# A change to a kernel

A Trainium2 kernel in raw Bass. Each change is traced through the code before it is run; then its result is given, and at the end why.

## The inputs

The reference program's inputs, by name, type and shape:

~~~text
x: float32 [16, 128, 128]
cond_256: float32 [16, 32]
fside_BxS_0: float32 [16, 128]
L0_cond_norm_w: float32 [128, 32]
L0_cond_up_w: float32 [1024, 128]
L0_cond_down_w: float32 [128, 512]
L1_cond_W_t1: float32 [128, 32]
L1_cond_b_t1: float32 [128]
L1_cond_W_t2: float32 [128, 128]
L1_cond_b_t2: float32 [128]
L1_cond_W_c: float32 [768, 128]
L1_cond_b_c: float32 [768]
L1_cond_W_qkv: float32 [384, 128]
L1_cond_b_qkv: float32 [384]
L1_cond_W_o: float32 [128, 128]
L1_cond_b_o: float32 [128]
L1_cond_W_f1: float32 [512, 128]
L1_cond_b_f1: float32 [512]
L1_cond_W_f2: float32 [128, 512]
L1_cond_b_f2: float32 [128]
L2_cond_weight: float32 [128]
L2_cond_bias: float32 [128]
L2_cond_lin_w: float32 [128, 32]
L2_cond_lin_b: float32 [128]
L3_cond_Wd: float32 [128, 128]
L3_cond_bd: float32 [128]
L3_cond_Wu: float32 [128, 128]
L3_cond_bu: float32 [128]
L3_cond_Wdd: float32 [16384, 32]
L3_cond_bdd: float32 [16384]
L3_cond_Wdu: float32 [16384, 32]
L3_cond_bdu: float32 [16384]
~~~

## The kernel

This version passes the check below. Parts that the changes do not touch are left out, as marked.

~~~python
from contextlib import ExitStack
import concourse.bass as bass
from concourse import mybir
ALU = mybir.AluOpType
ACT = mybir.ActivationFunctionType
F32 = mybir.dt.float32
BF16 = mybir.dt.bfloat16
F16 = mybir.dt.float16
AX_X = mybir.AxisListType.X
B = 16
P = 128
D = 128
FF = 512
NF = FF // D
CD = 32
NH = 16
DH = D // NH
GROUP = 4
FAST = (8, 4)
DEEP = (8, 4)
AHEAD_B = 2
AHEAD_C = 1
WIDE = (8, 4)
ROW = 64
NCH = NH // 2
NPROD = 6
NROW = NPROD * DH
NROWM = NROW + 3
HB = NH // 2
VW = DH + 2
VN = 128
VPAD = -(-VN // VW) - 1
QD = 32 // 8
ROUND16 = 1536.0
ROUND32 = 12582912.0
SM_SCALE = float(DH) ** -0.5
UP, QKV, WO, WF1, WF2 = 0, 1024, 1408, 1536, 2048
WC, WT2, WD, WU, BDD, BDU, VEC = 2560, 3328, 3456, 3584, 3712, 3840, 3968
NW = 4096
DW_BANK = (3, 4, 7, 5, 4, 5, 6, 5)
TURN_STEP = (0, 1, 3, 4, 7)
TURN_BANK = (7, 6, 6, 7, 7)
TURN_COL = (3072, 2560, 1024, 1536, 2048)
PARTS_B = (slice(0, 4), slice(4, B))
PARTS_C = (slice(0, 8), slice(8, B))
R_FSIDE, R_BT1, R_BT2, R_BC, R_BO, R_BF1, R_BF2, R_L2W, R_L2B, R_LINB, R_BD, NVEC = (
    0, 16, 17, 18, 24, 25, 29, 30, 31, 32, 33, 34)
G1, B1, G2, B2, A1, A2 = range(6)
def build_program(nc, t_in, out):
    ctx = ExitStack()
    with ctx:
        def sb(name, shape, dt=F32):
            return ctx.enter_context(nc.sbuf_tensor(name, shape, dt))
        def sem(name):
            return ctx.enter_context(nc.semaphore(name))
        bank = [ctx.enter_context(nc.psum_tensor(f"bank{i}", [P, 512], F32)) for i in range(3)]
        s_banks = ctx.enter_context(nc.psum_tensor("s_banks", [P, 2, 512], F32))
        st_banks = ctx.enter_context(nc.psum_tensor("st_banks", [P, 2, 512], F32))
        bank7 = ctx.enter_context(nc.psum_tensor("bank7", [P, 512], F32))
        bk = [bank[0][:, :], bank[1][:, :], bank[2][:, :], s_banks[:, 0, :], s_banks[:, 1, :],
              st_banks[:, 0, :], st_banks[:, 1, :], bank7[:, :]]
        bk16 = [b.bitcast(F16) for b in bk]
        bkb = [b.bitcast(BF16) for b in bk]
        ident = sb("ident", [P, P])
        ident16 = sb("ident16", [P, P], F16)
        identb = sb("identb", [P, P], BF16)
        ones = sb("ones", [P, P])
        neghalf = sb("neghalf", [P, B])
        nat = sb("nat", [P, NW])
        wt = sb("wt", [P, NW])
        down_nat = sb("down_nat", [P, FF])
        down_q = sb("down_q", [P, FF])
        down_t16 = sb("down_t16", [P, FF], F16)
        down_wT = sb("down_wT", [P, NF, D], F16)
        wmean = sb("wmean", [P, 4])
# ... lines 76 to 92 left out
        wdd_nat = sb("wdd_nat", [P, D * CD])
        wdu_nat = sb("wdu_nat", [P, D * CD])
        wdd_t = sb("wdd_t", [P, D * CD])
# ... lines 96 to 104 left out
        ssq = sb("ssq", [P, 2, B])
        rinv = sb("rinv", [P, B])
# ... lines 107 to 125 left out
        stack = sb("stack", [P, 4, 2, NH, ROW], BF16)
# ... lines 127 to 151 left out
        stack32 = stack[:, :, :, :, :].bitcast(F32)
# ... lines 153 to 167 left out
        def upto(eng, name, n):
            if not isinstance(n, int) or n > 0:
                eng.wait_ge(s[name], n)
        def pipeline(eng, step, lag, first, unroll, begun=0, then=None, ahead=0):
            for t in range(begun, first):
                step(t, t)
            with eng.Fori(0, (B - first) // unroll) as turn:
                for i in range(unroll):
                    step(turn * unroll + (first + i), first + i)
            for t in range(B, B + lag):
                step(t, t)
                if then and t >= B + ahead:
                    then(t - B - ahead, t - B - ahead)
        def at(t, *steps):
            return isinstance(t, int) and t in steps
        def on(t, lo, lag):
            return lo >= lag and not (isinstance(t, int) and t - lag >= B)
        def counted(t):
            return min(t + 1, B) if isinstance(t, int) else t + 1
        def col(ap, t):
            return ap[:, t] if isinstance(t, int) else ap[:, bass.ds(t, 1)]
        def tile(ap, t):
            return ap[:, t, :] if isinstance(t, int) else ap[:, bass.ds(t, 1), :].rearrange("p o d -> p (o d)")
        def pcol(ap, t):
            return ap[:, t:t + 1] if isinstance(t, int) else ap[:, bass.ds(t, 1)]
        def vec(r, n=1):
            return wt[:, VEC + r:VEC + r + n]
        block = ctx.enter_context(nc.Block())
        @block.sync
        def _(sp):
            def rows(a):
                return a.rearrange("(r p) d -> p r d", p=P)
            def nat3(c0, n):
                return nat[:, c0:c0 + n * D].rearrange("p (r d) -> p r d", d=D)
# ... lines 202 to 213 left out
            sp.dma_start(nat[:, WD:WD + D], t_in["L3_cond_Wd"]).then_inc(s["ld_w"], 16)
            sp.dma_start(wdd_nat[:, :], t_in["L3_cond_Wdd"].rearrange("(n d) h -> n (d h)", d=D)).then_inc(s["ld_wdd"], 16)
            vrow = nat[:, VEC:VEC + D]
            sp.dma_start(vrow[R_FSIDE:R_FSIDE + B, :], t_in["fside_BxS_0"]).then_inc(s["ld_vec"], 16)
# ... lines 218 to 231 left out
            for g in range(B // GROUP):
                sp.wait_ge(s["fin_ready"], GROUP * (g + 1))
                sp.dma_start(out_v[:, 4 * g:4 * g + 4, :], x[:, 4 * g:4 * g + 4, :]).then_inc(s["out_written"], 16)
            sp.wait_ge(s["out_written"], 16 * (B // GROUP))
        @block.gpsimd
        def _(pool):
            pool.memset(ident[:, :], 0.0).then_inc(s["const_ready"], 1)
            pool.memset(neghalf[:, :], -0.5).then_inc(s["const_ready"], 1)
            pool.memset(ones[:, :], 1.0).then_inc(s["const_ready"], 1)
            pool.wait_ge(s["const_ready"], 3)
            pool.affine_select(out=ident[:, :], in_=ident[:, :], compare_op=ALU.not_equal, fill=1.0, base=0,
                               pattern=[[-1, P]], channel_multiplier=1).then_inc(s["ident_ready"], 1)
            pool.memset(stack[:, :, :, :, :], 0.0).then_inc(s["stack_ready"], 1)
            pool.memset(hl_blocks[:, :, :, :], 0.0).then_inc(s["stack_ready"], 1)
            pool.wait_ge(s["stack_ready"], 2)
            pool.memset(stack[:, :, 1, :, NROW:NROWM], 1.0).then_inc(s["stack_ready"], 1)
            pool.memset(vaug[:, :, :, :], 1.0).then_inc(s["stack_ready"], 1)
            for g in range(B // GROUP):
                c = slice(GROUP * g, GROUP * (g + 1))
                pool.wait_ge(s["ms_ready"], g + 1)
                pool.tensor_tensor(rinv[:, c], ssq[:, 1, c], neghalf[:, c], ALU.pow).then_inc(s["rinv_ready"], 1)
            def quantise(t, lo):
                if on(t, lo, 2):
                    u = t - 2
                    i = (lo - 2) % 2
                    upto(pool, "hqTp_done", u - 1)
                    pool.wait_ge(s["qs_ready"], u + 1)
                    pool.sem_inc(s["pool_began"], 1)
                    pool.tensor_scalar(hq[:, i, :], hid[:, i, :], qs[:, i:i + 1], ROUND16, ALU.mult, ALU.add
                                       ).then_inc(s["hq_ready"], 1)
            pipeline(pool, quantise, 2, *FAST)
            def attention_norm(n):
                c = PARTS_B[n]
                pool.wait_ge(s["var_ready"], n + 1)
                pool.tensor_tensor(rstd[:, c], vtmp[:, 4, c], neghalf[:, c], ALU.pow).then_inc(s["rstd1_ready"], 1)
                pool.wait_ge(s["rstd1_ready"], n + 1)
                pool.tensor_tensor(shift[:, c], negmean[:, c], rstd[:, c], ALU.mult).then_inc(s["shift_ready"], 1)
            attention_norm(0)
            def duplicate(t, lo):
# ... lines 271 to 278 left out
                    def piece(a, n):
                        return a[:, :, n * w:(n + 1) * w]
                    def twice(a, n):
                        return piece(a, n).unsqueeze(2).broadcast_to([P, NH, 2, w])
# ... lines 283 to 287 left out
            for n, c in enumerate(PARTS_C):
                pool.wait_ge(s["var2_ready"], n + 1)
                pool.tensor_tensor(rstd[:, c], vtmp[:, 4, c], neghalf[:, c], ALU.pow).then_inc(s["rstd2_ready"], 1)
            def adapter(t, lo):
                if on(t, lo, 5):
# ... lines 293 to 296 left out
                    if lo - 5 >= 2:
                        pool.wait_ge(s["up_done"], u - 1)
                    pool.tensor_tensor(wd_now[:, i, :], tile(wd_b, u), wd_base[:, :], ALU.add).then_inc(s["wnow_ready"], 1)
                    pool.tensor_tensor(wu_now[:, i, :], tile(wu_b, u), wu_base[:, :], ALU.add).then_inc(s["wnow_ready"], 1)
                if on(t, lo, 3):
                    i = (lo - 3) % 2
# ... lines 303 to 308 left out
        def _(pe):
            pe.wait_ge(s["ident_ready"], 1)
            def turn(b, c0, n=4, rows=P):
                for j in range(n):
                    mm = pe.transpose(bk[b][:, j * D:j * D + rows], nat[0:rows, c0 + j * D:c0 + (j + 1) * D],
                                      ident[0:rows, 0:rows])
                mm.then_inc(s["natT_done"], 1)
            pe.wait_ge(s["ld_cond"], 16 * 4)
            pe.transpose(bk[3][:, 0:B], cond4[:, :, :].rearrange("b q h -> b (q h)"), ident[0:B, 0:B])
            for j, w in enumerate((wt1_nat, normw_nat, linw_nat)):
                mm = pe.transpose(bk[3][0:CD, (j + 1) * D:(j + 2) * D], w[:, :], ident[:, :])
            mm.then_inc(s["small_done"], 1)
            pe.wait_ge(s["ld_up"], 16)
            turn(0, 0)
            turn(1, 512)
            pe.wait_ge(s["small_ready"], 2)
            for j in (1, 0, 2):
                mm = pe.matmul(bk[4][:, j * B:(j + 1) * B], small[:, j, :], condT[0:CD, :], start=True, stop=True)
            mm.then_inc(s["vec1_done"], 1)
            pe.wait_ge(s["dsum_ready"], 1)
            pe.wait_ge(s["const_ready"], 3)
            pe.matmul(bk[2][:, 0:1], ones[:, :], wmean[:, 0:1], start=True, stop=True).then_inc(s["dtot_done"], 1)
            pe.wait_ge(s["down16_ready"], 1)
            pe.wait_ge(s["ident16_ready"], 2)
            for c in range(NF):
                mm = pe.transpose(bk16[5][:, c * D:(c + 1) * D], down_t16[:, c * D:(c + 1) * D], ident16[:, :])
            mm.then_inc(s["downT_done"], 1)
            pe.wait_ge(s["upT_ready"], 2)
            pe.wait_ge(s["wmean_ready"], 1)
            pe.wait_ge(s["z1_ready"], 1)
            def adapter_weights(n):
                w, k = (wdd_t, wdu_t)[n // 4], n % 4
                blocks = hl_blocks[:, :, :, :].rearrange("p r q b -> p (r q b)")
                for j in range(8):
                    e = min((j + 2) * 64, 512)
                    mm = pe.matmul(bk[DW_BANK[n]][:, j * 64:e], w[:, :].rearrange("p (a l) -> p l a", l=32)[:, 8 * k + j, :],
                                   blocks[:, 0:e - j * 64], start=True, stop=True)
                mm.then_inc(s["dw_done"], 1)
            def mlp_a(t, lo):
                if on(t, lo, 2):
                    u, i = t - 2, (lo - 2) % 2
                    pe.wait_ge(s["hT_ready"], u + 1)
                    if lo - 2 >= 2:
                        pe.wait_ge(s["hid_ready"], u - 1)
                    for j in (1, 0):
                        mm = pe.matmul(bk[(1, 3)[j] + i], hT[:, i, :], wt[:, UP + j * FF:UP + (j + 1) * FF],
                                       start=True, stop=True)
                    mm.then_inc(s["u_done"], 1)
                if on(t, lo, 0):
                    pe.wait_ge(s["h0_ready"], t + 1)
                    upto(pe, "hT_ready", t)
                    pe.transpose(bk[0][:, 0:P], h0[:, lo % 2, :], ident[:, :]).then_inc(s["hTp_done"], 1)
                if on(t, lo, 5):
                    u, i = t - 5, (lo - 5) % 2
                    pe.wait_ge(s["hqT_ready"], u + 1)
                    if lo == 5:
                        pe.wait_ge(s["wts_ready"], 3)
                    upto(pe, "x1_ready", u)
                    for c in range(NF):
                        mm = pe.matmul(bk[6][:, 0:D], hqT[:, i, c * D:(c + 1) * D], down_wT[:, c, :],
                                       start=(c == 0), stop=(c == NF - 1))
                    mm.then_inc(s["y_done"], 1)
                if on(t, lo, 4):
                    u, i = t - 4, (lo - 4) % 2
                    pe.wait_ge(s["hq_ready"], u + 1)
                    if lo == 4:
                        pe.wait_ge(s["downT_ready"], 1)
                    upto(pe, "hqT_ready", u)
                    for c in range(NF):
                        mm = pe.transpose(bk16[5][:, c * D:(c + 1) * D], hq[:, i, c * D:(c + 1) * D], ident16[:, :])
                    mm.then_inc(s["hqTp_done"], 1)
                if at(t, 0):
                    pe.wait_ge(s["ld_w"], 16 * 7)
                if at(t, *TURN_STEP):
                    n = TURN_STEP.index(t)
                    upto(pe, "wts_ready", n - 1)
                    if t == 7:
                        pe.wait_ge(s["z2_ready"], 1)
                        pe.wait_ge(s["wts_ready"], n)
                    turn(TURN_BANK[n], TURN_COL[n])
                if at(t, 2):
                    pe.wait_ge(s["ld_vec"], 16 * 14)
                    pe.wait_ge(s["wts_ready"], 1)
                    turn(7, WC + 1024, 3)
                    pe.transpose(bk[7][:, 3 * D:3 * D + NVEC], nat[0:NVEC, VEC:VEC + D], ident[0:NVEC, 0:NVEC]
                                 ).then_inc(s["natT_done"], 1)
                if at(t, 5):
                    pe.wait_ge(s["vecT_ready"], 2)
                    pe.wait_ge(s["s1_ready"], 1)
                    pe.wait_ge(s["wts_ready"], 4)
                    pe.matmul(bk[7][:, 0:B], wt[:, WT2:WT2 + D], z1[:, 2, :], start=True, stop=True
                              ).then_inc(s["vec2_done"], 1)
                if at(t, B):
                    pe.wait_ge(s["wts_ready"], 5)
                    pe.wait_ge(s["s2_ready"], 1)
                    for j in range(6):
                        mm = pe.matmul(bk[7][:, j * B:(j + 1) * B], wt[:, WC + j * D:WC + (j + 1) * D], z2[:, 2, :],
                                       start=True, stop=True)
                    mm.then_inc(s["cvec_done"], 1)
                if at(t, B + 2):
                    pe.wait_ge(s["hl_ready"], 1)
                    pe.wait_ge(s["wddt_ready"], 1)
                    pe.wait_ge(s["hid_ready"], B)
                if at(t, B + 4):
                    pe.wait_ge(s["cvec_ready"], 1)
                if at(t, B + 2, B + 3, B + 4):
                    adapter_weights(t - B - 2)
            def heads(hf):
                for c in range(4):
                    for j in range(2):
                        yield j, c, 4 * hf + c
            def values(u, slot, hf):
                pe.wait_ge(s["probs_ready"], 2 * u + hf + 1)
                v = vaug[:, slot, :, :].rearrange("p h w -> p (h w)")
                for j, c, ch in heads(hf):
                    w = slice((2 * ch + j) * VW, (2 * ch + j) * VW + VN)
                    mm = pe.matmul(bk[7][:, w], probs[:, hf, j, c, :], v[:, w], start=True, stop=True)
                mm.then_inc(s["pv_done"], 1)
            def rows_of(j, n):
                return slice(ROW * j, ROW * j + n)
            def stacked(b, i, which, done):
                for c in range(NCH):
                    mm = pe.transpose(bkb[b][:, c * P:(c + 1) * P],
                                      stack[:, i, which, 2 * c:2 * c + 2, :].rearrange("p h r -> p (h r)"), identb[:, :])
                mm.then_inc(s[done], 1)
            def plain_scores(u, i, hf):
                upto(pe, "max_ready", 2 * u + hf)
                for j, c, ch in heads(hf):
                    r = rows_of(j, NROW)
                    mm = pe.matmul(s_banks[:, j, c * P:(c + 1) * P], qst[r, ch, :], kst[r, i, ch, :],
                                   start=True, stop=True)
                mm.then_inc(s["s_done"], 1)
            def turned_scores(u, i, hf):
                upto(pe, "probs_ready", 2 * u + hf)
                for j, c, ch in heads(hf):
                    r = rows_of(j, NROWM)
                    mm = pe.matmul(st_banks[:, j, c * P:(c + 1) * P], kst[r, i, ch, :], qst2[r, ch, :],
                                   start=True, stop=True)
                mm.then_inc(s["st_done"], 1)
            def attend(t, lo):
                a, b, c, d = t - 2, t - 3, t - 4, t - 5
                if at(t, 0):
                    pe.wait_ge(s["hT_ready"], B)
                    pe.wait_ge(s["hid_ready"], B)
                if at(t, 3):
                    pe.wait_ge(s["x1_ready"], B)
                if on(t, lo, 2):
                    pe.wait_ge(s["dup_ready"], a + 1)
                    pe.wait_ge(s["qk_ready"], 2 * min(t, B) if isinstance(t, int) else 2 * t)
                    stacked(1, (lo - 2) % 4, 0, "qp_done")
                if on(t, lo, 2):
# ... lines 460 to 469 left out
                if on(t, lo, 3):
                    pe.wait_ge(s["m_ready"], b + 1)
                    pe.wait_ge(s["kst_ready"], min(t - 1, B) if isinstance(t, int) else t - 1)
                    stacked(2, (lo - 3) % 4, 0, "q2_done")
                if at(t, B + 2):
                    pe.wait_ge(s["max_ready"], 2 * B)
                    pe.wait_ge(s["wddt_ready"], 2)
                    adapter_weights(4)
                if at(t, B + 3):
# ... lines 479 to 522 left out
            def mlp_c(t, lo):
# ... lines 524 to 548 left out
                if on(t, lo, 1):
# ... lines 550 to 553 left out
                    for c in range(NF):
                        mm = pe.matmul(bk[1 + i][:, c * P:(c + 1) * P], wt[:, WF1 + c * D:WF1 + (c + 1) * D], h2T[:, i, :],
                                       start=True, stop=True)
                    mm.then_inc(s["f1_done"], 1)
                if on(t, lo, 0):
                    pe.wait_ge(s["xn2_ready"], t + 1)
# ... lines 560 to 581 left out
        def _(act):
            act.dma_start(cond4[:, :, :], t_in["cond_256"].unsqueeze(1).broadcast_to([B, 4, CD])).then_inc(s["ld_cond"], 16)
            act.dma_start(normw_nat[:, :], t_in["L0_cond_norm_w"]).then_inc(s["ld_cond"], 16)
            act.dma_start(wt1_nat[:, :], t_in["L1_cond_W_t1"]).then_inc(s["ld_cond"], 16)
            act.dma_start(linw_nat[:, :], t_in["L2_cond_lin_w"]).then_inc(s["ld_cond"], 16)
            act.wait_ge(s["natT_done"], 2)
            act.copy(wt[:, 512:1024], bk[1]).then_inc(s["upT_ready"], 1)
            act.wait_ge(s["downT_done"], 1)
            act.copy(down_wT[:, :, :].rearrange("p c d -> p (c d)"), bk16[5][:, 0:FF]).then_inc(s["downT_ready"], 1)
            act.wait_ge(s["scale0_ready"], 1)
            def mlp_a(t, lo):
                if on(t, lo, 0):
                    act.wait_ge(s["rinv_ready"], t // GROUP + 1 if isinstance(t, int) else B // GROUP)
                    if lo >= 2:
                        act.wait_ge(s["hTp_done"], t - 1)
                    act.activation(h0[:, lo % 2, :], tile(x, t), ACT.Copy, scale=pcol(rinv, t)).then_inc(s["h0_ready"], 1)
                if on(t, lo, 2):
                    i = (lo - 2) % 2
                    act.wait_ge(s["u_done"], t - 2 + 1)
                    act.activation(gate[:, i, :], bk[3 + i], ACT.Gelu).then_inc(s["gate_ready"], 1)
                if on(t, lo, 0):
                    act.wait_ge(s["hTp_done"], t + 1)
                    act.activation(hT[:, lo % 2, :], bk[0][:, 0:P], ACT.Copy, scale=pcol(scale0, t)).then_inc(s["hT_ready"], 1)
                if on(t, lo, 4):
                    i = (lo - 4) % 2
                    act.wait_ge(s["hqTp_done"], t - 4 + 1)
                    act.activation(hqT[:, i, :], bk16[5][:, 0:FF], ACT.Copy, bias=-ROUND16).then_inc(s["hqT_ready"], 1)
                if at(t, *TURN_STEP):
                    n = TURN_STEP.index(t)
                    act.wait_ge(s["natT_done"], n + 3 + 2 * (n > 1))
                    act.copy(wt[:, TURN_COL[n]:TURN_COL[n] + 512], bk[TURN_BANK[n]]).then_inc(s["wts_ready"], 1)
                if at(t, 2):
                    act.wait_ge(s["natT_done"], 6)
                    act.copy(wt[:, VEC:VEC + NVEC], bk[7][:, 384:384 + NVEC]).then_inc(s["vecT_ready"], 1)
                    act.copy(wt[:, 3584:3968], bk[7][:, 0:384]).then_inc(s["vecT_ready"], 1)
                if at(t, 3):
                    act.wait_ge(s["z1_ready"], 3)
                    act.wait_ge(s["vecT_ready"], 1)
                    act.activation(z1[:, 1, :], z1[:, 0, :], ACT.Tanh, scale=0.5).then_inc(s["th1_ready"], 1)
                    act.activation(tanb[:, :], z2[:, 1, :], ACT.Tanh, bias=vec(R_LINB)).then_inc(s["th1_ready"], 1)
                if at(t, 6):
                    act.wait_ge(s["z2_ready"], 1)
                    act.activation(z2[:, 1, :], z2[:, 0, :], ACT.Tanh, scale=0.5).then_inc(s["th2_ready"], 1)
            def adapter_out(n):
                act.wait_ge(s["dw_done"], n + 1)
                dst = (wd_b, wu_b)[n // 4][:, :, :].rearrange("p b (q l) -> p l q b", q=4)
                k = n % 4
                act.copy(dst[:, 8 * k:8 * k + 8, :, :], bk[DW_BANK[n]].rearrange("p (l q b) -> p l q b", l=8, q=4)
                         ).then_inc(s["dw_ready"], 1)
            def attend(t, lo):
# ... lines 632 to 642 left out
                if on(t, lo, 2):
                    act.wait_ge(s["qp_done"], t - 2 + 1)
                    act.copy(qst[:, :, :].rearrange("p c k -> p (c k)"), bkb[1]).then_inc(s["qst_ready"], 1)
                if on(t, lo, 0):
                    act.wait_ge(s["h1Tp_done"], t + 1)
                    act.activation(h1T[:, :], bk[0][:, 0:P], ACT.Identity, bias=pcol(cvec[:, B1, :], t),
                                   scale=pcol(cvec[:, G1, :], t)).then_inc(s["h1T_ready"], 1)
                def exps(hf):
                    act.wait_ge(s["st_done"], 2 * b + hf + 1)
                    upto(act, "pv_done", 2 * b + hf - 1)
                    act.activation(probs[:, hf].rearrange("p j c q -> p j (c q)"), st_banks[:, :, :], ACT.Exp,
                                   scale=SM_SCALE).then_inc(s["probs_ready"], 1)
# ... lines 655 to 706 left out
        def _(dve):
            dve.sem_inc(s["x2_ready"], 1)
            def squares(g):
                c = slice(GROUP * g, GROUP * (g + 1))
                dve.wait_ge(s_x[g], 16)
                dve.tensor_tensor(x1[:, c, :], x[:, c, :], x[:, c, :], ALU.mult).then_inc(s["ssq_ready"], 1)
                dve.wait_ge(s["ssq_ready"], 2 * g + 1)
                dve.tensor_reduce(ssq[:, 0, c], x1[:, c, :], AX_X, ALU.add).then_inc(s["ssq_ready"], 1)
                dve.wait_ge(s["ssq_ready"], 2 * g + 2)
                dve.tensor_scalar(ssq[:, 1, c], ssq[:, 0, c], 1.0 / D, 1e-6, ALU.mult, ALU.add).then_inc(s["ms_ready"], 1)
            dve.wait_ge(s["ident_ready"], 1)
            dve.tensor_copy(ident16[:, :], ident[:, :]).then_inc(s["ident16_ready"], 1)
            dve.tensor_copy(identb[:, :], ident[:, :]).then_inc(s["ident16_ready"], 1)
            squares(0)
            dve.wait_ge(s["ld_down"], 16)
# ... lines 722 to 724 left out
            dve.tensor_copy(condT[:, :], bk[3][:, 0:B]).then_inc(s["small_ready"], 1)
            dve.tensor_copy(small[:, :, :].rearrange("p a d -> p (a d)"), bk[3][0:CD, D:4 * D]).then_inc(s["small_ready"], 1)
            dve.wait_ge(s["natT_done"], 1)
            dve.tensor_copy(wt[:, 0:512], bk[0]).then_inc(s["upT_ready"], 1)
            dve.wait_ge(s["vec1_done"], 1)
            dve.tensor_scalar(scale0[:, :], bk[4][:, B:2 * B], 1.0, None, ALU.add).then_inc(s["scale0_ready"], 1)
            dve.tensor_copy(z1[:, 2, :], bk[4][:, 0:B])
            dve.tensor_copy(z2[:, 1, :], bk[4][:, 2 * B:3 * B]).then_inc(s["z1_ready"], 1)
            dve.wait_ge(s["dtot_done"], 1)
            dve.tensor_scalar(wmean[:, 1:2], bk[2][:, 0:1], 1.0 / (D * FF), 1e-5, ALU.mult, ALU.max
                              ).then_inc(s["wmean_ready"], 1)
            dve.wait_ge(s["wmean_ready"], 1)
            dve.reciprocal(wmean[:, 2:3], wmean[:, 1:2]).then_inc(s["wround_ready"], 1)
            dve.wait_ge(s["wround_ready"], 1)
            dve.tensor_scalar(down_q[:, :], down_nat[:, :], wmean[:, 2:3], ROUND32, ALU.mult, ALU.add
                              ).then_inc(s["wround_ready"], 1)
            dve.wait_ge(s["wround_ready"], 2)
            dve.tensor_scalar(down_nat[:, :], down_q[:, :], -ROUND32, 1.0, ALU.add, ALU.min).then_inc(s["wround_ready"], 1)
            dve.wait_ge(s["wround_ready"], 3)
            dve.tensor_scalar(down_t16[:, :], down_nat[:, :], -1.0, None, ALU.max).then_inc(s["down16_ready"], 1)
            def aggregate(n, parts, agg, var):
                c = parts[n]
                me, mo = bnst[:, c, 1], bnst[:, c, 4]
                dve.tensor_tensor(vtmp[:, 0, c], me, mo, ALU.add)
                dve.tensor_tensor(vtmp[:, 1, c], me, mo, ALU.subtract)
                dve.tensor_tensor(vtmp[:, 2, c], bnst[:, c, 2], bnst[:, c, 5], ALU.add).then_inc(s[agg], 1)
                dve.wait_ge(s[agg], 2 * n + 1)
                dve.tensor_scalar(negmean[:, c], vtmp[:, 0, c], -0.5, None, ALU.mult)
                dve.tensor_tensor(vtmp[:, 3, c], vtmp[:, 1, c], vtmp[:, 1, c], ALU.mult)
                dve.tensor_scalar(vtmp[:, 5, c], vtmp[:, 2, c], 1.0 / D, 1e-5, ALU.mult, ALU.add).then_inc(s[agg], 1)
                dve.wait_ge(s[agg], 2 * n + 2)
                dve.scalar_tensor_tensor(out=vtmp[:, 4, c], in0=vtmp[:, 3, c], scalar=0.25, in1=vtmp[:, 5, c],
                                         op0=ALU.mult, op1=ALU.add).then_inc(s[var], 1)
            def mlp_a(t, lo):
                if at(t, 0):
                    squares(1)
                if at(t, 1):
                    squares(2)
                    squares(3)
                    dve.wait_ge(s["ld_wdd"], 16)
                    dve.transpose(wdd_t[:, :], wdd_nat[:, :]).then_inc(s["wddt_ready"], 1)
                if at(t, B):
                    dve.wait_ge(s["bn1_ready"], PARTS_B[0].stop)
                    aggregate(0, PARTS_B, "agg_ready", "var_ready")
                if on(t, lo, 2):
                    u, i = t - 2, (lo - 2) % 2
                    dve.wait_ge(s["gate_ready"], u + 1)
                    if lo - 2 >= 2:
                        dve.wait_ge(s["hq_ready"], u - 1)
                    dve.tensor_tensor(hid[:, i, :], bk[1 + i], gate[:, i, :], ALU.mult).then_inc(s["hid_ready"], 1)
                if on(t, lo, 5):
                    u = t - 5
                    dve.wait_ge(s["y_done"], u + 1)
                    dve.scalar_tensor_tensor(out=tile(x1, u), in0=bk[6][:, 0:D], scalar=pcol(osc, u), in1=tile(x, u),
                                             op0=ALU.mult, op1=ALU.add).then_inc(s["x1_ready"], 1)
                if on(t, lo, 2):
                    u, i = t - 2, (lo - 2) % 2
                    dve.wait_ge(s["hid_ready"], u + 1)
                    dve.tensor_reduce(amax[:, i:i + 1], hid[:, i, :], AX_X, ALU.max, apply_absolute_value=True
                                      ).then_inc(s["amax_ready"], 1)
# ... lines 785 to 788 left out
                if on(t, lo, 2):
# ... lines 790 to 793 left out
                    dve.wait_ge(s["s127_ready"], u + 1)
                    dve.reciprocal(qs[:, i:i + 1], s127[:, i:i + 1]).then_inc(s["qs_ready"], 1)
                    dve.tensor_scalar(pcol(osc, u), s127[:, i:i + 1], wmean[:, 1:2], None, ALU.mult
                                      ).then_inc(s["osc_ready"], 1)
                if at(t, 3):
                    dve.wait_ge(s["stack_ready"], 4)
                    for q in range(4):
                        r = slice(CD * q, CD * q + CD)
                        for n in range(2):
                            d = dve.tensor_scalar(hl_blocks[r, n, q, :], condT[r, :], 0.1, None, ALU.mult)
                    d.then_inc(s["hl_ready"], 1)
                if at(t, 3):
                    dve.wait_ge(s["vecT_ready"], 1)
                    dve.tensor_scalar(z1[:, 0, :], z1[:, 2, :], vec(R_BT1), None, ALU.add).then_inc(s["z1_ready"], 1)
                    dve.tensor_scalar(w2[:, :], vec(R_L2W), vec(R_L2W), None, ALU.mult).then_inc(s["z1_ready"], 1)
                if at(t, 4):
                    dve.wait_ge(s["th1_ready"], 2)
                    dve.scalar_tensor_tensor(out=z1[:, 2, :], in0=z1[:, 1, :], scalar=1.0, in1=z1[:, 0, :],
                                             op0=ALU.add, op1=ALU.mult).then_inc(s["th1_ready"], 1)
                    dve.tensor_scalar(c2[:, 0, :], tanb[:, :], vec(R_L2B), vec(R_L2W), ALU.add, ALU.mult
                                      ).then_inc(s["c2_ready"], 1)
                    dve.wait_ge(s["th1_ready"], 3)
                    dve.tensor_scalar(z1[:, 2, :], z1[:, 2, :], 0.5, None, ALU.mult).then_inc(s["s1_ready"], 1)
                    dve.wait_ge(s["c2_ready"], 1)
                    dve.tensor_scalar(c2[:, 1, :], c2[:, 0, :], vec(R_L2B), None, ALU.add).then_inc(s["c2_ready"], 1)
                if at(t, 6):
                    dve.wait_ge(s["vec2_done"], 1)
                    dve.scalar_tensor_tensor(out=z2[:, 0, :], in0=bk[7][:, 0:B], scalar=vec(R_BT2), in1=vec(R_FSIDE, B),
                                             op0=ALU.add, op1=ALU.add).then_inc(s["z2_ready"], 1)
                if at(t, 7):
                    dve.wait_ge(s["th2_ready"], 1)
                    dve.scalar_tensor_tensor(out=z2[:, 2, :], in0=z2[:, 1, :], scalar=1.0, in1=z2[:, 0, :],
                                             op0=ALU.add, op1=ALU.mult).then_inc(s["th2_ready"], 1)
                    dve.wait_ge(s["th2_ready"], 2)
                    dve.tensor_scalar(z2[:, 2, :], z2[:, 2, :], 0.5, None, ALU.mult).then_inc(s["s2_ready"], 1)
                if at(t, B + 1):
                    dve.wait_ge(s["cvec_done"], 1)
                    dve.tensor_tensor(cvec[:, :, :], bk[7][:, 0:6 * B].rearrange("p (j b) -> p j b", b=B),
                                      vec(R_BC, 6).unsqueeze(2).broadcast_to([P, 6, B]), ALU.add
                                      ).then_inc(s["cvec_ready"], 1)
                    dve.wait_ge(s["vecT_ready"], 2)
                    dve.scalar_tensor_tensor(out=wd_base[:, :], in0=wt[:, BDD:BDD + D], scalar=0.1, in1=wt[:, WD:WD + D],
                                             op0=ALU.mult, op1=ALU.add).then_inc(s["base_ready"], 1)
                    dve.scalar_tensor_tensor(out=wu_base[:, :], in0=wt[:, BDU:BDU + D], scalar=0.1, in1=wt[:, WU:WU + D],
                                             op0=ALU.mult, op1=ALU.add).then_inc(s["base_ready"], 1)
                    dve.wait_ge(s["cvec_ready"], 1)
                    dve.tensor_scalar(boa1[:, :], cvec[:, A1, :], vec(R_BO), None, ALU.mult).then_inc(s["aux_ready"], 1)
                    dve.tensor_scalar(bfa2[:, :], cvec[:, A2, :], vec(R_BF2), None, ALU.mult).then_inc(s["aux_ready"], 1)
                if at(t, B + 2):
                    dve.wait_ge(s["ld_wdu"], 16)
                    dve.wait_ge(s["wddt_ready"], 1)
                    dve.transpose(wdu_t[:, 0:D * CD // 2], wdu_nat[:, 0:D * CD // 2])
            def attend(t, lo):
                a, b, c, d = t - 2, t - 3, t - 4, t - 5
                def values_in():
                    dve.tensor_tensor(vaug[:, lo % 4, 0:NH, 0:DH], bk[1][:, 2 * D:3 * D].rearrange("p (h d) -> p h d", d=DH),
                                      bqkv[:, 2 * D:3 * D].rearrange("p (h d) -> p h d", d=DH), ALU.add
                                      ).then_inc(s["qk_ready"], 1)
# ... lines 852 to 873 left out
                def maxima(hf):
                    dve.wait_ge(s["s_done"], 2 * a + hf + 1)
                    o = nmax[:, HB * hf:HB * (hf + 1)].rearrange("p (c j) -> p j c", j=2)
                    dve.tensor_reduce(o, s_banks[:, :, :].rearrange("p j (c k) -> p j c k", k=P), AX_X, ALU.max,
                                      negate=True).then_inc(s["max_ready"], 1)
# ... lines 879 to 963 left out
_INS = ['x', 'cond_256', 'fside_BxS_0', 'L0_cond_norm_w', 'L0_cond_up_w', 'L0_cond_down_w', 'L1_cond_W_t1',
# ... lines 965 to 968 left out
def kernel(**inputs):
# ... lines 970 to 975 left out
    for name in _INS:
        a = _np.ascontiguousarray(inputs[name])
        arrays[f"in_{name}_dram"] = a
        args[name] = nc.dram_tensor(f"in_{name}_dram", a.shape, _mybir.dt.from_np(a.dtype), kind="ExternalInput").ap()
    out = nc.dram_tensor("out_dram", (B, P, D), _mybir.dt.float32, kind="ExternalOutput").ap()
# ... lines 981 to 984 left out
~~~

## The check

Each version is built for the chip and then run in the instruction-level simulator with its race detector on. The run must end, and the outputs must be finite and agree with the reference within bounds. A version can fail by a data race, a semaphore race, a deadlock, NaN or inf, wrong values, a read of memory that it has not written, or a refusal by the build. The simulator fills memory that was never written with NaN and refuses most reads of bytes that still belong to an earlier tile.

## Change 1, to the kernel above

~~~diff
--- before.py
+++ after.py
@@ -38,8 +38,8 @@
 WC, WT2, WD, WU, BDD, BDU, VEC = 2560, 3328, 3456, 3584, 3712, 3840, 3968
 NW = 4096
 DW_BANK = (3, 4, 7, 5, 4, 5, 6, 5)
-TURN_STEP = (0, 1, 3, 4, 7)
-TURN_BANK = (7, 6, 6, 7, 7)
+TURN_STEP = (2, 3, 5, 6, B + 2)
+TURN_BANK = (7, 6, 7, 7, 2)
 TURN_COL = (3072, 2560, 1024, 1536, 2048)
 PARTS_B = (slice(0, 4), slice(4, B))
 PARTS_C = (slice(0, 8), slice(8, B))
@@ -241,16 +241,20 @@
             pool.wait_ge(s["const_ready"], 3)
             pool.affine_select(out=ident[:, :], in_=ident[:, :], compare_op=ALU.not_equal, fill=1.0, base=0,
                                pattern=[[-1, P]], channel_multiplier=1).then_inc(s["ident_ready"], 1)
-            pool.memset(stack[:, :, :, :, :], 0.0).then_inc(s["stack_ready"], 1)
+            pool.memset(stack32, 0.0).then_inc(s["stack_ready"], 1)
+            def root(g):
+                c = slice(GROUP * g, GROUP * (g + 1))
+                pool.wait_ge(s["ms_ready"], g + 1)
+                pool.tensor_tensor(rinv[:, c], ssq[:, 1, c], neghalf[:, c], ALU.pow).then_inc(s["rinv_ready"], 1)
+            root(0)
             pool.memset(hl_blocks[:, :, :, :], 0.0).then_inc(s["stack_ready"], 1)
             pool.wait_ge(s["stack_ready"], 2)
             pool.memset(stack[:, :, 1, :, NROW:NROWM], 1.0).then_inc(s["stack_ready"], 1)
             pool.memset(vaug[:, :, :, :], 1.0).then_inc(s["stack_ready"], 1)
-            for g in range(B // GROUP):
-                c = slice(GROUP * g, GROUP * (g + 1))
-                pool.wait_ge(s["ms_ready"], g + 1)
-                pool.tensor_tensor(rinv[:, c], ssq[:, 1, c], neghalf[:, c], ALU.pow).then_inc(s["rinv_ready"], 1)
+            root(1)
             def quantise(t, lo):
+                if at(t, 4, 5):
+                    root(t - 2)
                 if on(t, lo, 2):
                     u = t - 2
                     i = (lo - 2) % 2
@@ -313,14 +317,14 @@
                     mm = pe.transpose(bk[b][:, j * D:j * D + rows], nat[0:rows, c0 + j * D:c0 + (j + 1) * D],
                                       ident[0:rows, 0:rows])
                 mm.then_inc(s["natT_done"], 1)
+            pe.wait_ge(s["ld_up"], 16)
+            turn(0, 0)
+            turn(1, 512)
             pe.wait_ge(s["ld_cond"], 16 * 4)
             pe.transpose(bk[3][:, 0:B], cond4[:, :, :].rearrange("b q h -> b (q h)"), ident[0:B, 0:B])
             for j, w in enumerate((wt1_nat, normw_nat, linw_nat)):
                 mm = pe.transpose(bk[3][0:CD, (j + 1) * D:(j + 2) * D], w[:, :], ident[:, :])
             mm.then_inc(s["small_done"], 1)
-            pe.wait_ge(s["ld_up"], 16)
-            turn(0, 0)
-            turn(1, 512)
             pe.wait_ge(s["small_ready"], 2)
             for j in (1, 0, 2):
                 mm = pe.matmul(bk[4][:, j * B:(j + 1) * B], small[:, j, :], condT[0:CD, :], start=True, stop=True)
@@ -328,14 +332,6 @@
             pe.wait_ge(s["dsum_ready"], 1)
             pe.wait_ge(s["const_ready"], 3)
             pe.matmul(bk[2][:, 0:1], ones[:, :], wmean[:, 0:1], start=True, stop=True).then_inc(s["dtot_done"], 1)
-            pe.wait_ge(s["down16_ready"], 1)
-            pe.wait_ge(s["ident16_ready"], 2)
-            for c in range(NF):
-                mm = pe.transpose(bk16[5][:, c * D:(c + 1) * D], down_t16[:, c * D:(c + 1) * D], ident16[:, :])
-            mm.then_inc(s["downT_done"], 1)
-            pe.wait_ge(s["upT_ready"], 2)
-            pe.wait_ge(s["wmean_ready"], 1)
-            pe.wait_ge(s["z1_ready"], 1)
             def adapter_weights(n):
                 w, k = (wdd_t, wdu_t)[n // 4], n % 4
                 blocks = hl_blocks[:, :, :, :].rearrange("p r q b -> p (r q b)")
@@ -362,7 +358,7 @@
                     u, i = t - 5, (lo - 5) % 2
                     pe.wait_ge(s["hqT_ready"], u + 1)
                     if lo == 5:
-                        pe.wait_ge(s["wts_ready"], 3)
+                        pe.wait_ge(s["wts_ready"], 2)
                     upto(pe, "x1_ready", u)
                     for c in range(NF):
                         mm = pe.matmul(bk[6][:, 0:D], hqT[:, i, c * D:(c + 1) * D], down_wT[:, c, :],
@@ -377,29 +373,37 @@
                     for c in range(NF):
                         mm = pe.transpose(bk16[5][:, c * D:(c + 1) * D], hq[:, i, c * D:(c + 1) * D], ident16[:, :])
                     mm.then_inc(s["hqTp_done"], 1)
-                if at(t, 0):
+                if at(t, 1):
+                    pe.wait_ge(s["down16_ready"], 1)
+                    pe.wait_ge(s["ident16_ready"], 2)
+                    for c in range(NF):
+                        mm = pe.transpose(bk16[5][:, c * D:(c + 1) * D], down_t16[:, c * D:(c + 1) * D], ident16[:, :])
+                    mm.then_inc(s["downT_done"], 1)
+                    pe.wait_ge(s["upT_ready"], 2)
+                    pe.wait_ge(s["wmean_ready"], 1)
+                    pe.wait_ge(s["z1_ready"], 1)
+                if at(t, 2):
                     pe.wait_ge(s["ld_w"], 16 * 7)
+                if at(t, B + 2):
+                    pe.wait_ge(s["hid_ready"], B)
                 if at(t, *TURN_STEP):
                     n = TURN_STEP.index(t)
-                    upto(pe, "wts_ready", n - 1)
-                    if t == 7:
-                        pe.wait_ge(s["z2_ready"], 1)
+                    if n > 1:
+                        pe.wait_ge(s["vecT_ready"], 2)
                         pe.wait_ge(s["wts_ready"], n)
                     turn(TURN_BANK[n], TURN_COL[n])
-                if at(t, 2):
+                if at(t, 4):
                     pe.wait_ge(s["ld_vec"], 16 * 14)
                     pe.wait_ge(s["wts_ready"], 1)
                     turn(7, WC + 1024, 3)
                     pe.transpose(bk[7][:, 3 * D:3 * D + NVEC], nat[0:NVEC, VEC:VEC + D], ident[0:NVEC, 0:NVEC]
                                  ).then_inc(s["natT_done"], 1)
-                if at(t, 5):
-                    pe.wait_ge(s["vecT_ready"], 2)
+                if at(t, 7):
                     pe.wait_ge(s["s1_ready"], 1)
                     pe.wait_ge(s["wts_ready"], 4)
                     pe.matmul(bk[7][:, 0:B], wt[:, WT2:WT2 + D], z1[:, 2, :], start=True, stop=True
                               ).then_inc(s["vec2_done"], 1)
-                if at(t, B):
-                    pe.wait_ge(s["wts_ready"], 5)
+                if at(t, B + 1):
                     pe.wait_ge(s["s2_ready"], 1)
                     for j in range(6):
                         mm = pe.matmul(bk[7][:, j * B:(j + 1) * B], wt[:, WC + j * D:WC + (j + 1) * D], z2[:, 2, :],
@@ -408,7 +412,6 @@
                 if at(t, B + 2):
                     pe.wait_ge(s["hl_ready"], 1)
                     pe.wait_ge(s["wddt_ready"], 1)
-                    pe.wait_ge(s["hid_ready"], B)
                 if at(t, B + 4):
                     pe.wait_ge(s["cvec_ready"], 1)
                 if at(t, B + 2, B + 3, B + 4):
@@ -450,6 +453,8 @@
                 if at(t, 0):
                     pe.wait_ge(s["hT_ready"], B)
                     pe.wait_ge(s["hid_ready"], B)
+                if at(t, 2):
+                    pe.wait_ge(s["wts_ready"], 5)
                 if at(t, 3):
                     pe.wait_ge(s["x1_ready"], B)
                 if on(t, lo, 2):
@@ -586,9 +591,6 @@
             act.dma_start(linw_nat[:, :], t_in["L2_cond_lin_w"]).then_inc(s["ld_cond"], 16)
             act.wait_ge(s["natT_done"], 2)
             act.copy(wt[:, 512:1024], bk[1]).then_inc(s["upT_ready"], 1)
-            act.wait_ge(s["downT_done"], 1)
-            act.copy(down_wT[:, :, :].rearrange("p c d -> p (c d)"), bk16[5][:, 0:FF]).then_inc(s["downT_ready"], 1)
-            act.wait_ge(s["scale0_ready"], 1)
             def mlp_a(t, lo):
                 if on(t, lo, 0):
                     act.wait_ge(s["rinv_ready"], t // GROUP + 1 if isinstance(t, int) else B // GROUP)
@@ -599,6 +601,8 @@
                     i = (lo - 2) % 2
                     act.wait_ge(s["u_done"], t - 2 + 1)
                     act.activation(gate[:, i, :], bk[3 + i], ACT.Gelu).then_inc(s["gate_ready"], 1)
+                if at(t, 0):
+                    act.wait_ge(s["scale0_ready"], 1)
                 if on(t, lo, 0):
                     act.wait_ge(s["hTp_done"], t + 1)
                     act.activation(hT[:, lo % 2, :], bk[0][:, 0:P], ACT.Copy, scale=pcol(scale0, t)).then_inc(s["hT_ready"], 1)
@@ -606,20 +610,23 @@
                     i = (lo - 4) % 2
                     act.wait_ge(s["hqTp_done"], t - 4 + 1)
                     act.activation(hqT[:, i, :], bk16[5][:, 0:FF], ACT.Copy, bias=-ROUND16).then_inc(s["hqT_ready"], 1)
+                if at(t, 1):
+                    act.wait_ge(s["downT_done"], 1)
+                    act.copy(down_wT[:, :, :].rearrange("p c d -> p (c d)"), bk16[5][:, 0:FF]).then_inc(s["downT_ready"], 1)
                 if at(t, *TURN_STEP):
                     n = TURN_STEP.index(t)
                     act.wait_ge(s["natT_done"], n + 3 + 2 * (n > 1))
                     act.copy(wt[:, TURN_COL[n]:TURN_COL[n] + 512], bk[TURN_BANK[n]]).then_inc(s["wts_ready"], 1)
-                if at(t, 2):
+                if at(t, 4):
                     act.wait_ge(s["natT_done"], 6)
                     act.copy(wt[:, VEC:VEC + NVEC], bk[7][:, 384:384 + NVEC]).then_inc(s["vecT_ready"], 1)
                     act.copy(wt[:, 3584:3968], bk[7][:, 0:384]).then_inc(s["vecT_ready"], 1)
-                if at(t, 3):
+                if at(t, 5):
                     act.wait_ge(s["z1_ready"], 3)
                     act.wait_ge(s["vecT_ready"], 1)
                     act.activation(z1[:, 1, :], z1[:, 0, :], ACT.Tanh, scale=0.5).then_inc(s["th1_ready"], 1)
                     act.activation(tanb[:, :], z2[:, 1, :], ACT.Tanh, bias=vec(R_LINB)).then_inc(s["th1_ready"], 1)
-                if at(t, 6):
+                if at(t, B):
                     act.wait_ge(s["z2_ready"], 1)
                     act.activation(z2[:, 1, :], z2[:, 0, :], ACT.Tanh, scale=0.5).then_inc(s["th2_ready"], 1)
             def adapter_out(n):
@@ -733,15 +740,6 @@
             dve.wait_ge(s["dtot_done"], 1)
             dve.tensor_scalar(wmean[:, 1:2], bk[2][:, 0:1], 1.0 / (D * FF), 1e-5, ALU.mult, ALU.max
                               ).then_inc(s["wmean_ready"], 1)
-            dve.wait_ge(s["wmean_ready"], 1)
-            dve.reciprocal(wmean[:, 2:3], wmean[:, 1:2]).then_inc(s["wround_ready"], 1)
-            dve.wait_ge(s["wround_ready"], 1)
-            dve.tensor_scalar(down_q[:, :], down_nat[:, :], wmean[:, 2:3], ROUND32, ALU.mult, ALU.add
-                              ).then_inc(s["wround_ready"], 1)
-            dve.wait_ge(s["wround_ready"], 2)
-            dve.tensor_scalar(down_nat[:, :], down_q[:, :], -ROUND32, 1.0, ALU.add, ALU.min).then_inc(s["wround_ready"], 1)
-            dve.wait_ge(s["wround_ready"], 3)
-            dve.tensor_scalar(down_t16[:, :], down_nat[:, :], -1.0, None, ALU.max).then_inc(s["down16_ready"], 1)
             def aggregate(n, parts, agg, var):
                 c = parts[n]
                 me, mo = bnst[:, c, 1], bnst[:, c, 4]
@@ -757,12 +755,25 @@
                                          op0=ALU.mult, op1=ALU.add).then_inc(s[var], 1)
             def mlp_a(t, lo):
                 if at(t, 0):
+                    dve.wait_ge(s["wmean_ready"], 1)
+                    dve.reciprocal(wmean[:, 2:3], wmean[:, 1:2]).then_inc(s["wround_ready"], 1)
+                    dve.wait_ge(s["wround_ready"], 1)
+                    dve.tensor_scalar(down_q[:, :], down_nat[:, :], wmean[:, 2:3], ROUND32, ALU.mult, ALU.add
+                                      ).then_inc(s["wround_ready"], 1)
+                    dve.wait_ge(s["wround_ready"], 2)
+                    dve.tensor_scalar(down_nat[:, :], down_q[:, :], -ROUND32, 1.0, ALU.add, ALU.min).then_inc(s["wround_ready"], 1)
+                    dve.wait_ge(s["wround_ready"], 3)
+                    dve.tensor_scalar(down_t16[:, :], down_nat[:, :], -1.0, None, ALU.max).then_inc(s["down16_ready"], 1)
+                if at(t, 1):
                     squares(1)
-                if at(t, 1):
-                    squares(2)
-                    squares(3)
+                if at(t, 3, 4):
+                    squares(t - 1)
+                if at(t, 4, 5, 6, 7):
                     dve.wait_ge(s["ld_wdd"], 16)
-                    dve.transpose(wdd_t[:, :], wdd_nat[:, :]).then_inc(s["wddt_ready"], 1)
+                    q = slice((t - 4) * D * CD // 4, (t - 3) * D * CD // 4)
+                    e = dve.transpose(wdd_t[:, q], wdd_nat[:, q])
+                    if t == 7:
+                        e.then_inc(s["wddt_ready"], 1)
                 if at(t, B):
                     dve.wait_ge(s["bn1_ready"], PARTS_B[0].stop)
                     aggregate(0, PARTS_B, "agg_ready", "var_ready")
@@ -802,11 +813,11 @@
                         for n in range(2):
                             d = dve.tensor_scalar(hl_blocks[r, n, q, :], condT[r, :], 0.1, None, ALU.mult)
                     d.then_inc(s["hl_ready"], 1)
-                if at(t, 3):
+                if at(t, 5):
                     dve.wait_ge(s["vecT_ready"], 1)
                     dve.tensor_scalar(z1[:, 0, :], z1[:, 2, :], vec(R_BT1), None, ALU.add).then_inc(s["z1_ready"], 1)
                     dve.tensor_scalar(w2[:, :], vec(R_L2W), vec(R_L2W), None, ALU.mult).then_inc(s["z1_ready"], 1)
-                if at(t, 4):
+                if at(t, 6):
                     dve.wait_ge(s["th1_ready"], 2)
                     dve.scalar_tensor_tensor(out=z1[:, 2, :], in0=z1[:, 1, :], scalar=1.0, in1=z1[:, 0, :],
                                              op0=ALU.add, op1=ALU.mult).then_inc(s["th1_ready"], 1)
@@ -816,17 +827,17 @@
                     dve.tensor_scalar(z1[:, 2, :], z1[:, 2, :], 0.5, None, ALU.mult).then_inc(s["s1_ready"], 1)
                     dve.wait_ge(s["c2_ready"], 1)
                     dve.tensor_scalar(c2[:, 1, :], c2[:, 0, :], vec(R_L2B), None, ALU.add).then_inc(s["c2_ready"], 1)
-                if at(t, 6):
+                if at(t, B):
                     dve.wait_ge(s["vec2_done"], 1)
                     dve.scalar_tensor_tensor(out=z2[:, 0, :], in0=bk[7][:, 0:B], scalar=vec(R_BT2), in1=vec(R_FSIDE, B),
                                              op0=ALU.add, op1=ALU.add).then_inc(s["z2_ready"], 1)
-                if at(t, 7):
+                if at(t, B + 1):
                     dve.wait_ge(s["th2_ready"], 1)
                     dve.scalar_tensor_tensor(out=z2[:, 2, :], in0=z2[:, 1, :], scalar=1.0, in1=z2[:, 0, :],
                                              op0=ALU.add, op1=ALU.mult).then_inc(s["th2_ready"], 1)
                     dve.wait_ge(s["th2_ready"], 2)
                     dve.tensor_scalar(z2[:, 2, :], z2[:, 2, :], 0.5, None, ALU.mult).then_inc(s["s2_ready"], 1)
-                if at(t, B + 1):
+                if at(t, B + 2):
                     dve.wait_ge(s["cvec_done"], 1)
                     dve.tensor_tensor(cvec[:, :, :], bk[7][:, 0:6 * B].rearrange("p (j b) -> p j b", b=B),
                                       vec(R_BC, 6).unsqueeze(2).broadcast_to([P, 6, B]), ALU.add
~~~

### Trace

1. The diff in order.
 - Constants: `TURN_STEP` becomes (2, 3, 5, 6, B + 2) and `TURN_BANK` (7, 6, 7, 7, 2).
 - Pool: the zero memset goes through `stack32`; the `rinv` powers become `root(0)`, `root(1)`, and `root(2)`, `root(3)` at steps 4 and 5.
 - PE head: `turn(0, 0)` and `turn(1, 512)` move ahead of the `cond4` transposes. The `down_t16` transposes (bank 5) and the waits on `upT_ready`, `wmean_ready`, `z1_ready` leave the head.
 - PE `mlp_a`: those go to step 1; the first `y` waits `wts_ready` 2; the turns, the vec block, vec2 and cvec get new steps; `attend` step 2 waits `wts_ready` 5.
 - ACT: the `down_wT` copy moves to step 1; the `scale0_ready` wait moves behind the `h0` of step 0; small blocks move later.
 - DVE: weight rounding moves to step 0, squares to 1, 3, 4; the `wdd` transpose is in quarters at 4 to 7; the z1, z2 and cvec blocks move later.

2. The `natT_done` count. PE increments: two head turns give 2, n=0 at t=2 gives 3, n=1 at t=3 gives 4, the two at t=4 give 6, n=2 gives 7, n=3 gives 8, n=4 at t=18 gives 9. ACT waits `n + 3 + 2 * (n > 1)`: 3, 4, 7, 8, 9, and 6 for the vec block at t=4. All agree.

3. Banks 7 and 6. Bank 7 is written at t=2, then at t=4 after `wts_ready` 1, at t=5 after `vecT_ready` 2, at t=6 after `wts_ready` 3, at t=7 after `wts_ready` 4. Each wait covers ACT's preceding read. Bank 6 is written at t=3; the first `y` at t=5 waits `wts_ready` 2, which is ACT's copy of n=1. vec2's result in bank 7 stays until DVE reads it at t=B; cvec overwrites it at B+1 behind `s2_ready`, which descends from that read. Closed.

4. Bank 2 at B+2. Does the turn overwrite an unread `u`? PE waits `hid_ready` B first, so DVE has read banks 1 and 2 for every u. ACT reads bank 2 at its step B+2; PE's next bank 2 write printed is `stacked(2, ...)` at attend step 3, behind `wts_ready` 5 at step 2. Part of attend is left out. WF2 is first needed in `mlp_c`, later still.

5. The late chain z2, th2, s2, cvec. DVE at t=16 needs `vec2_done` from PE t=7; ACT t=16 waits `z2_ready`; DVE t=17 waits `th2_ready` 1 and gives `s2_ready`; PE t=17 waits that and gives `cvec_done`; DVE t=18 reads it; PE t=20 waits `cvec_ready` before bank 7 is used by `adapter_weights(2)`. No wait points back to a later step of its own chain, so no cycle here.

6. Roots and squares. DVE squares(1) at t=1 feeds `root(1)`, on which Pool blocks before its pipeline; DVE t=1 needs nothing from quantise. ACT's t=4 needs `rinv_ready` 2; the loop needs 4, from roots at Pool t=4 and 5, fed by squares at DVE t=3 and 4. Pool by then has done u=0 and 1, whose `qs_ready` comes from DVE t=2 and 3. `stack_ready` reaches 4 before `root(1)`, so DVE t=3 is served. No cycle. `stack32` is the bitcast view of the same bytes, with half the elements; 1.0 is written only after `stack_ready` 2.

7. Removed waits in the PE head. They stood in front of all of `mlp_a`; now they stand at t=1, after the step's own `on(t, lo, 0)` part. Which banks does PE write earlier? At t=0 only this runs:
 `pe.wait_ge(s["h0_ready"], t + 1)`, `upto(pe, "hT_ready", t)` (skipped, since t = 0), then `pe.transpose(bk[0][:, 0:P], h0[:, lo % 2, :], ...)`.
 Bank 0 holds `turn(0, 0)`, the transposed up weights, until DVE runs `dve.tensor_copy(wt[:, 0:512], bk[0]).then_inc(s["upT_ready"], 1)`. Does anything order that read before PE's write at t=0?

8. Direct PE waits before that write: `ident_ready`, `ld_up`, `ld_cond`, `small_ready` 2, `dsum_ready` 1, `const_ready` 3, `h0_ready` 1. `small_ready` 2 is incremented by the two DVE copies just in front of the bank 0 copy, so it proves nothing about that copy. `dsum_ready` guards `wmean[:, 0:1]`. Its increment is on an unprinted line, but DVE waits `dtot_done` later and PE gives that only after `dsum_ready`; in DVE's order the only unprinted place ahead of that wait is lines 722 to 724, before the bank 0 copy. The printed ACT head has none, and neither has Pool's.

9. Through `h0_ready`: ACT's head waits `natT_done` 2, copies bank 1, then at t=0 waits `rinv_ready` 1 and issues `h0`. `rinv_ready` 1 is `root(0)`, after `ms_ready` 1, which is `squares(0)`, placed on DVE before the bank 0 copy. Formerly ACT first waited `scale0_ready`, which DVE gives after that copy; now `act.wait_ge(s["scale0_ready"], 1)` under `at(t, 0)` comes after `h0`. So this path is cut as well, and the direct `upT_ready` wait is gone from in front. Nothing is left that orders the two.

10. Does the timing happen to separate them? After `small_ready` 2 DVE starts a 512-column PSUM read, while PE has three small matmuls, the `wmean` matmul, then the transpose if `h0` is ready. The overlap is possible but not certain, as `root(0)` sits behind the big `stack32` memset. The Trainium skill's PSUM page says a TensorE write and a VectorE read of one bank and quadrant together raise a collision, with wrong data for the reader. The accesses also overlap in columns 0 to 127, so an early transpose would replace weights by `h0` data.

11. The later trips of bank 0: at t=1 PE waits `hT_ready` 1, which ACT gives after `scale0_ready`, so the read is ordered there. Only t=0 is exposed. Banks 1 to 4 are first rewritten at t=2 or 3, behind the step 1 waits on `upT_ready`, `wmean_ready` and `z1_ready`. Bank 5: `downT_done`, then ACT's copy, then PE's `downT_ready` wait at lo 4.

12. The quartered transpose: four 1024-column pieces cover 0 to 4095; only the t=7 piece increments `wddt_ready`. VectorE's queue is strict FIFO by the skill's tensor page, and the reader at B+2 waits that last increment; the first `wdu` half likewise carries none. Nothing further.

13. Weighing: counts and cycles agree, and operands remain legal. One fault stands: PE's first `h0` transpose into bank 0 is ordered with DVE's read of the up weights by no semaphore, directly or by way of ACT and Pool. A race detector that follows semaphores should report it; only one that looks at time overlap could let it through, with values then right. The forecast is a data race on bank 0.

Verdict before the run: it fails with a data race (chance of passing: 18 in 100).

### Result

The version failed with a data race.

~~~text
PsumBankConflict: PSUM bank conflict (core 0): PE WRITE(bank0) and the earlier DVE READ(bank0) both use PSUM bank 0, partitions 0-31, and nothing orders them: the earlier instruction is DVE instruction #9 and engine PE is only synchronized with DVE instructions through #8.
Prior Instruction I-3396 : DVE TensorCopy wait:S[natT_done]>=1 out=[dt.float32@wt_set:[[4096, 128], [1, 512]]] in=[dt.float32@bank0_set:[[512, 128], [1, 512]]]  update:S[upT_ready]++1
Current Instruction I-446 :  PE Matmult wait:S[h0_ready]>=1 out=[dt.float32@bank0_set:[[512, 128], [1, 128]]] in=[dt.float32@ident_set:[[128, 128], [1, 128]], dt.float32@h0_set:[[256, 128], [1, 128]]] start_tensor_calc=True stop_tensor_calc=True is_transpose=True tile_size=(128, 128) tile_position=(0, 0)  update:S[hTp_done]++1
~~~

## Trying a fix

Steps 7 to 9 of the trace found this fault: DVE instruction #9 is the `bank0` copy that increments `upT_ready`, and PE, synchronized through #8 only, writes the bank after `h0_ready`. The `upT_ready` wait must return in front of `mlp_a`; the other moved waits may stay.

~~~diff
--- before.py
+++ after.py
@@ -333,4 +333,5 @@
             pe.wait_ge(s["const_ready"], 3)
             pe.matmul(bk[2][:, 0:1], ones[:, :], wmean[:, 0:1], start=True, stop=True).then_inc(s["dtot_done"], 1)
+            pe.wait_ge(s["upT_ready"], 2)
             def adapter_weights(n):
                 w, k = (wdd_t, wdu_t)[n // 4], n % 4
@@ -380,5 +381,4 @@
                         mm = pe.transpose(bk16[5][:, c * D:(c + 1) * D], down_t16[:, c * D:(c + 1) * D], ident16[:, :])
                     mm.then_inc(s["downT_done"], 1)
-                    pe.wait_ge(s["upT_ready"], 2)
                     pe.wait_ge(s["wmean_ready"], 1)
                     pe.wait_ge(s["z1_ready"], 1)
~~~

Only the DVE copy of bank 0 and the ACT copy of bank 1 increment `upT_ready` in the printed code, so a count of 2 proves both reads finished. Both copies need only head work that PE has already issued, so no cycle arises. The wait also still precedes the first use of the up weights. The remaining risk is a later fault that this early stop hid, perhaps around bank 2 in the left-out lines of `attend`; a pass is likely. Chance of passing: 85 in 100.

The patched version passed the check.

The run confirms that the moved wait orders the pair and that no further fault shows in the simulator; the patched version was not run on a chip. The patch cures the fault and gives up only the overlap of that copy with the first `h0` transpose.

"must return in front of `mlp_a`" is too strong: `at(t, 0)`, before the transpose, would do. "need only head work" holds of PE's part: DVE's copy also follows `squares(0)` and `ld_down`.

## Why change 1 failed

The deciding rule, in the Trainium skill's PSUM page and in the message, is that two engines on one bank and quadrant must be ordered. By that page a chip raises `PSUM_COLLISION` when they overlap; the message does not say whether they do. In the passing kernel PE's head wait on `upT_ready` and ACT's `scale0_ready` wait in front of `h0` both protected the pair.

The trace in hindsight. The forecast was right. Step 9, building on steps 7 and 8, decided it, and all three hold.

The result settles the doubt in step 13 whether the detector might let the pair through: it reported it as unordered. Step 10's timing remains unsettled. The orders of steps 3 to 6 and 11 survive in the patched version, which passes the simulator, as do the three unincremented quarter transposes of step 12, which that step closed on queue order and the last quarter's increment. Step 4 leaned partly on left-out `attend` lines, and step 8 inferred the place of the `dsum_ready` increment from unprinted lines 722 to 724.

To carry over. When a wait that guards a whole pipeline is moved into one of its steps, list every PSUM bank and every buffer that the engine uses before the wait's new place, and check for each that some remaining wait puts that use after the other engines' earlier conflicting accesses, including paths through other engines whose own waits moved.
